# A change to a kernel

A Trainium2 kernel in raw Bass for eight cores. Each change is traced through the code before it is run; then its result is given, and at the end why.

## The inputs

From the reference program:

~~~python
kernel_name = 'mk_seq_preln_d1_jaxref_r2_bf8abe'
_drawn_inputs = setup_inputs
def setup_inputs(seed: int=0):
    np.random.seed(seed)
    _w = jnp.asarray
    def _L0_attn_setup():
        import jax, jax.numpy as jnp
        import numpy as np
        import math
        B, T, E, H = (4, 1024, 512, 16)
        D = E // H
        rng = jax.random.key(seed)
        k1, k2, k3, k4, k5 = jax.random.split(rng, 5)
        scale_w = 1.0 / math.sqrt(E)
        return {'query': jax.random.normal(k1, (B, T, E), jnp.float32), 'key': jax.random.normal(k2, (B, T, E), jnp.float32), 'value': jax.random.normal(k3, (B, T, E), jnp.float32), 'in_proj_weight': jax.random.normal(k4, (3 * E, E), jnp.float32) * scale_w, 'out_proj_weight': jax.random.normal(k5, (E, E), jnp.float32) * scale_w}
    _L0_attn_in = _L0_attn_setup()
    def _L0_ffn_setup():
        import jax, jax.numpy as jnp
        import numpy as np
        from jax import lax
        T, B, I, M, O = (128, 64, 512, 512, 512)
        def _xavier(key, shape):
            fan_out, fan_in = shape
            limit = float(np.sqrt(6.0 / (fan_in + fan_out)))
            return jax.random.uniform(key, shape, jnp.float32, -limit, limit)
        key = jax.random.key(seed)
        ks = jax.random.split(key, 9)
        x = jax.random.normal(ks[0], (T, B, I), jnp.float32)
        return {'x': x, 'wf': _xavier(ks[1], (M, I)), 'uf': _xavier(ks[2], (M, M)), 'bf': jnp.zeros((M,), jnp.float32), 'wi': _xavier(ks[3], (M, I)), 'ui': _xavier(ks[4], (M, M)), 'bi': jnp.zeros((M,), jnp.float32), 'wc': _xavier(ks[5], (M, I)), 'uc': _xavier(ks[6], (M, M)), 'bc': jnp.zeros((M,), jnp.float32), 'wo': _xavier(ks[7], (O, I)), 'uo': _xavier(ks[8], (O, M)), 'bo': jnp.zeros((O,), jnp.float32), 'in_c': jnp.zeros((M,), jnp.float32)}
    _L0_ffn_in = _L0_ffn_setup()
    _d = {'L0_attn_query': _L0_attn_in['query'], 'L0_attn_key': _L0_attn_in['key'], 'L0_attn_value': _L0_attn_in['value'], 'L0_attn_in_proj_weight': _L0_attn_in['in_proj_weight'], 'L0_attn_out_proj_weight': _L0_attn_in['out_proj_weight'], 'L0_ffn_wf': _L0_ffn_in['wf'], 'L0_ffn_uf': _L0_ffn_in['uf'], 'L0_ffn_bf': _L0_ffn_in['bf'], 'L0_ffn_wi': _L0_ffn_in['wi'], 'L0_ffn_ui': _L0_ffn_in['ui'], 'L0_ffn_bi': _L0_ffn_in['bi'], 'L0_ffn_wc': _L0_ffn_in['wc'], 'L0_ffn_uc': _L0_ffn_in['uc'], 'L0_ffn_bc': _L0_ffn_in['bc'], 'L0_ffn_wo': _L0_ffn_in['wo'], 'L0_ffn_uo': _L0_ffn_in['uo'], 'L0_ffn_bo': _L0_ffn_in['bo'], 'L0_ffn_in_c': _L0_ffn_in['in_c']}
    _x0 = _d['L0_attn_query']
    _d['L0_attn_query'] = jax.random.normal(jax.random.fold_in(jax.random.key(seed), 1), (8, 1024, 512), dtype=_x0.dtype)
    del _x0
    return _d
def setup_inputs(seed=0):
    import zlib
    import numpy as np
    out = dict(_drawn_inputs(seed))
    spreads = {'L0_ffn_bf': (0.0, 0.795),
     'L0_ffn_bi': (0.0, 0.713),
     'L0_ffn_bc': (0.0, 0.1),
     'L0_ffn_bo': (0.0, 0.1),
     'L0_ffn_in_c': (0.0, 0.8)}
    factors = {}
    for name, (base, spread) in spreads.items():
        noise = np.random.default_rng([zlib.crc32(name.encode()), seed]).standard_normal(out[name].shape)
        drawn = base * np.exp(spread * noise) if base else spread * noise
        out[name] = jnp.asarray(drawn.astype(out[name].dtype))
    for name, factor in factors.items():
        out[name] = (out[name] * factor).astype(out[name].dtype)
    return out
~~~

## The kernel

This version passes the check below. Parts that the changes do not touch are left out, as marked.

~~~python
from contextlib import ExitStack
import numpy as np
import concourse.bass as bass
from concourse import mybir
ALU = mybir.AluOpType
ACT = mybir.ActivationFunctionType
AX_X = mybir.AxisListType.X
F32 = mybir.dt.float32
F16 = mybir.dt.float16
BF16 = mybir.dt.bfloat16
U32 = mybir.dt.uint32
CORES = 8
P = 128
B, T, E = 8, 1024, 512
H, D = 16, 32
NQ = T // CORES
TT = T // P
OWN = NQ // TT
EC = E // P
HG = P // D
NG = H // HG
GROUPS = B * NG
UNITS = TT
HALF = T // 2
HL = 2
PASSES = ((0, 0), (0, 1), (1, 0))
MAX_PIECES = (("early", 0), ("early", 2), ("late", 0), ("early", 1), ("early", 3), ("late", 1))
NMAX = len(MAX_PIECES)
MAX_AT = {1: (0,), 2: (1,), 3: (2,), 4: (3, 4), 5: (5,)}
LATE = slice(P // 2, P)
VW = 2 * D + 1
GATES = 3
LN_EPS = 1e-5
EXPONENT = 0x7F800000
W_TOP = 4.0
FF_TOP = 4096.0
SHIFT_ROW = 32768.0
MASKED = -3.0e38
K_SLOTS = 3
LAG = 3
WORK, MAXB, SCB, PVB = 0, 3, 5, 7
WORK_BANKS = MAXB - WORK
FF_ORDER = ("wo", "wf", "wi", "uf", "ui", "wc", "uc", "uo")
FF = len(FF_ORDER)
OF_STATE = [int(name[0] == "u") for name in FF_ORDER]
PIECES = FF * EC
STACK_DMAS = 3 * HG
TOPS_AT, TOPS_SKIP, SPLITS_AT, SCALE_LATER = (1, 6, 7), ((1, 1), (2, 1)), (0, 6), 3
ROUNDS = ((0, 1), (1, 2), (2, 3), (3, 5))
# ... lines 50 to 55 stand in the diff
KEYS_AT = {0: ((0, 0), (0, 1)), 1: ((1, 0),), 2: ((1, 1),)}
VALUES_AT = {3: ((0, 0),), 4: ((0, 1),), 5: ((1, 0),), 6: ((1, 1),)}
STATS_AT, MOMENTS_OUT_AT, MOMENTS_IN_AT, CHUNKS_AT = (-9, -8, -1, 0), 2, 6, (12, 14, 20, 28)
LOAD_FIRST_AT, LOAD_AFTER = (2, 4), 6
CHUNK_STAGES = ((0, "center"), (3, "scale"), (4, "chunk_high"), (5, "remainder"))
THIRD_STATS_AT, THIRD_LATER, THIRD_CHUNKS_AT = (6, 7, 9, 10), 8, (17, 19, 25, 27)
SECOND_AT = {-2: (("center", 0), ("scale", 0), ("center", 1), ("center", 3)),
             -1: (("chunk_high", 0), ("scale", 1), ("remainder", 0), ("center", 2)),
             0: (("chunk_high", 1), ("scale", 2), ("remainder", 1), ("scale", 3)), 1: (("chunk_high", 2), ("remainder", 2)),
             2: (("chunk_high", 3),), 3: (("remainder", 3), ("fill_ones", None))}
ENDING = {(6, 6): (("load_ff", 0),), (5, 6): (("load_ff", 1),), (4, 6): (("load_ff", 2),), (4, 3): tuple(("load_x2", b) for b in range(B - 2)),
          (3, 6): (("load_ff", 3),), (3, 5): (("output_x", 0),), (2, 0): (("output_x_copy", 0),),
          (2, 2): (("output_x", 1), ("output_x_copy", 1)), (2, 3): (("output_x", 2), ("output_x_copy", 2), ("load_x2", B - 2)),
          (2, 5): (("output_x", 3), ("output_x_copy", 3)), (1, 0): (("output_x", 4), ("output_x_copy", 4)),
          (1, 1): (("output_x", 5), ("output_x_copy", 5)), (1, 2): (("output_x", 6), ("output_x_copy", 6)), (1, 3): (("state_start",),), (1, 4): (("gate_x", 0, 0),),
          (1, 5): (("gate_x", 0, 1),)}
def unit_index(n, u):
    return n * UNITS + u
def normalisation():
    at = {}
    def put(unit, *step):
        at.setdefault(unit, []).append(step)
    for b in range(2, B):
        start = (b - 2) * NG * UNITS
        later = start + (THIRD_LATER if b == 2 else 0)
        chunks = THIRD_CHUNKS_AT if b == 2 else CHUNKS_AT
        for pair, unit in enumerate(THIRD_STATS_AT if b == 2 else STATS_AT):
            put(start + unit, "token_stats", b, pair)
        put(later + MOMENTS_OUT_AT, "token_moments", b)
        put(later + MOMENTS_IN_AT, "moments_in", b)
        for e, first in enumerate(chunks):
            put(start + (LOAD_FIRST_AT[e] if e < 2 else chunks[e - 2] + LOAD_AFTER), "load_chunk", b, e)
            for after, stage in CHUNK_STAGES:
                put(start + first + after, stage, b, e)
    return at
def timeline():
    steps = []
    def add(*step):
        steps.append(step)
# ... lines 95 to 158 left out
    for t in range(TT):
        if t:
            add("values_low", 0, t - 1)
        if t == 7:
            add("max_parts", 0)
        second_batch(t - TT)
        for part in range(2):
            add("values_in", 0, t, part)
        if t == TT - 1:
            add("max_rows", 0)
        if t == 0:
            add("keys_low", 1, 1)
        if t == 1:
            add("keys_stack", 1)
            add("weight_rows", 3)
            add("weight_split", 3)
        if t == 3:
            add("weight_low", 3)
        if 4 <= t <= 6:
            add("max_chunk", 0, 2 * (t - 4))
            add("max_chunk", 0, 2 * (t - 4) + 1)
    add("values_low", 0, TT - 1)
    later = normalisation()
    tops, splits, lows = list(range(PIECES)), list(range(PIECES)), []
    for n in range(GROUPS):
        b, g = divmod(n, NG)
        for u in range(UNITS):
            if u == UNITS - 1 and n + 1 < GROUPS:
                add("max_rows", n + 1)
            if u or n + 2 >= GROUPS:
                add("scores", n, u)
            else:
                add("keys", n + 2, *KEYS_AT[0][0])
                add("scores", n, u)
            if u == 6 and n + 1 < GROUPS:
# ... lines 194 to 201 stand in the diff
            if (n, u) == (GROUPS - 3, 3):
                add("keys_low", GROUPS - 1, 1)
            for step in maxima[:1]:
                add(*step)
            if n + 2 < GROUPS:
                for half, part in KEYS_AT.get(u, ())[0 if u else 1:]:
                    add("keys", n + 2, half, part)
            if b + 1 < B:
                for k, part in VALUES_AT.get(u, ()):
                    add("values_in", b + 1, 2 * g + k, part)
                if (g, u) == (0, 7):
                    add("queries", b + 1)
            for step in maxima[1:]:
                add(*step)
            if u in (1, 3) and n + 2 < GROUPS and (n, u) != (GROUPS - 3, 3):
# ... lines 217 to 222 stand in the diff
                if b and (g, u) == at:
                    add(stage, b - 1)
            if u >= LAG:
                add("values", n, u - LAG)
            elif n:
                add("values", n - 1, u - LAG + UNITS)
                if u == LAG - 1:
                    add("heads_copy", n - 1)
            if lows:
                add("piece_low", lows.pop(0))
            if tops and u in TOPS_AT and (n, u) not in TOPS_SKIP:
                add("piece_top", tops.pop(0))
                if not tops:
                    add("piece_reduce")
                    scale_at = unit_index(n, u) + SCALE_LATER
            elif not tops and unit_index(n, u) == scale_at - 2:
                add("piece_turn")
            elif not tops and unit_index(n, u) == scale_at - 1:
                add("piece_row")
            elif not tops and unit_index(n, u) == scale_at:
                add("piece_scale")
            elif splits and not tops and unit_index(n, u) > scale_at and u in SPLITS_AT:
                add("piece_high", splits[0])
                lows.append(splits.pop(0))
            for step in ENDING.get((GROUPS - n, u), ()):
                add(*step)
    for u in range(UNITS - LAG, UNITS):
        add("values", GROUPS - 1, u)
    add("heads_copy", GROUPS - 1)
    last_tail = [(stage, B - 1) for stage in TAIL]
    def beside(t, count):
        for _ in range(count):
            if t == 0:
                add(*last_tail.pop(0))
# ... lines 257 to 296 left out
def build(nc, a):
    with ExitStack() as ctx:
# ... lines 299 to 301 left out
        def sem(name):
            return ctx.enter_context(nc.semaphore(name))
        def slots(name, count=2):
            return [sem(f"{name}{s}") for s in range(count)]
# ... lines 306 to 308 left out
        x1_dram = scratch("x1_dram", (B, P, E), F32)
# ... lines 310 to 341 left out
        x1 = sb("x1", [P, E], F32)
# ... lines 343 to 388 left out
        zx_slots = [ks[:, slot * HG * T:slot * HG * T + B * E].bitcast(F32).rearrange("p (b e) -> p b e", b=B // 2)
                    for slot in ((GROUPS - 3) % K_SLOTS, (GROUPS - 2) % K_SLOTS)]
        zx = [zx_slots[b // (B // 2)][:, b % (B // 2)] for b in range(B)]
        x1_all = pt[:, 0:2 * B * E].bitcast(F32).rearrange("p (b e) -> p b e", b=B)
        c_parts = kstage[:, :].rearrange("p (s l e q) -> p s l e q", s=2, l=HL, e=EC)
        gates = xs[:, 0:2 * GATES * NQ].rearrange("p (s g q) -> p s g q", s=2, g=GATES)
        fc, ig, total = (xs[:, (2 * GATES + i) * NQ:(2 * GATES + i + 1) * NQ] for i in range(3))
        c = xs[:, (2 * GATES + 3) * NQ:(2 * GATES + 3 + EC) * NQ].rearrange("p (e q) -> p e q", e=EC)
        bo_row, state = piece[:, 0:E], piece[:, E:2 * E]
        pre = xt[:, 0:2 * E].rearrange("p (s e) -> p s e", s=2)
        h_out = xt[:, 2 * E:4 * E].rearrange("p (s e) -> p s e", s=2)
        ps = ctx.enter_context(nc.psum_tensor("ps", [P, 8, E], F32))
        made, mask_loaded, masks_made, misc_loaded = sem("made"), sem("mask_loaded"), sem("masks_made"), sem("misc_loaded")
        own = sem("own")
        xs_first_loaded, xt_first_loaded = slots("xs_first_loaded", TT // 2), slots("xt_first_loaded", EC)
        mean_turned, first_shifted = sem("mean_turned"), sem("first_shifted")
        first_normed, first_high, first_low, first_turned = sem("first_normed"), sem("first_high"), slots("first_low"), slots("first_turned")
        xs_loaded, stats_done, var_done, eps_added = slots("xs_loaded"), sem("stats_done"), sem("var_done"), sem("eps_added")
        moments_done, moments_stored, moments_loaded = sem("moments_done"), sem("moments_stored"), sem("moments_loaded")
        xt_loaded, centered, scaled = slots("xt_loaded"), sem("centered"), sem("scaled")
        xn_high, xn_done = sem("xn_high"), sem("xn_done")
        w_loaded, w_top, w_all, w_scaled = slots("w_loaded", 4), sem("w_top"), sem("w_all"), sem("w_scaled")
        w_turned, w_row = sem("w_turned"), sem("w_row")
        w_in_place, w_high, w_done = sem("w_in_place"), sem("w_high"), sem("w_done")
        work_ready = sem("work_ready")
        k_high, k_done, k_stacked = sem("k_high"), sem("k_done"), sem("k_stacked")
        q_high, q_done, q_stacked = sem("q_high"), sem("q_done"), sem("q_stacked")
        v_high, v_done = sem("v_high"), sem("v_done")
        max_ready, max_read, max_split, max_in = sem("max_ready"), sem("max_read"), sem("max_split"), sem("max_in")
        scores_ready, exp_done, p_done, values_done = sem("scores_ready"), sem("exp_done"), sem("p_done"), sem("values_done")
        heads_copied, heads_normed = sem("heads_copied"), sem("heads_normed")
        parts_high, parts_done, turned_done = sem("parts_high"), sem("parts_done"), sem("turned_done")
        own_loaded, x1_done, x1_stored = sem("own_loaded"), sem("x1_done"), sem("x1_stored")
        var2_done, eps2_added, rstd2_done, x2_normed, x2_stored = sem("var2_done"), sem("eps2_added"), sem("rstd2_done"), sem("x2_normed"), sem("x2_stored")
        piece_loaded, piece_topped = slots("piece_loaded"), sem("piece_topped")
        ff_topped, ff_rowed, ff_scaled = sem("ff_topped"), sem("ff_rowed"), sem("ff_scaled")
        piece_high, piece_done, piece_stored = sem("piece_high"), sem("piece_done"), slots("piece_stored")
        w_gates_loaded, u_gates_loaded = slots("w_gates_loaded", GATES), slots("u_gates_loaded", GATES)
        w_out_loaded, u_out_loaded = sem("w_out_loaded"), sem("u_out_loaded")
        x2_loaded, x1_loaded = slots("x2_loaded", B), sem("x1_loaded")
# ... lines 429 to 435 stand in the diff
            return ps[:, bank_of(use), :]
        def tokens_at(b, pair):
            return xs_first[:, 2 * pair:2 * pair + 2] if b < 2 else xs_v[:, pair % 2]
        def chunk_at(b, e):
            return xt_second[:, e - 2] if b == 1 and e >= 2 else xt_v[:, e % 2]
        def by_gpsimd(i):
            return i > 0
        def shared(b):
            return b == 1
        def chunk_index(b, e):
            return (b - 1) * EC + e
        def turned_tile(t):
            return work(USE["first_turn", t]).bitcast(F16).rearrange("p (l e t) -> p l e t", l=HL, e=EC)
        def run(stages):
            for stage, *at in TIMELINE:
                if stage in stages:
                    stages[stage](*at)
        def values_until(n):
            return n * UNITS
        block = ctx.enter_context(nc.Block())
        @block.sync
        def _(sp):
            def load_tokens(b, pair):
                if b == 1:
                    for s in range(2):
                        sp.wait_ge(first_low[s], pair + 1)
                elif b and (b, pair) >= (2, 2):
                    sp.wait_ge(stats_done, b * TT + 2 * (pair - 1))
                tokens = a["x_nat"][b]
                if b == 0:
                    tokens = tokens.rearrange("p t e -> (p t) e").rearrange("(t p) e -> p t e", p=P)
                sp.dma_start(tokens_at(b, pair), tokens[:, 2 * pair:2 * pair + 2, :]
                             ).then_inc(xs_first_loaded[pair] if b < 2 else xs_loaded[pair % 2], 16)
            def load_chunk(b, e):
# ... lines 470 to 520 left out
                             moments_dram[b].rearrange("r t -> (r t)").partition_broadcast(P)).then_inc(moments_loaded, 16)
            def keys_low(n, half):
                if half == 0:
                    return
                sp.wait_ge(k_done, 2 * n + 2)
                if n >= K_SLOTS:
                    sp.wait_ge(scores_ready, unit_index(n - K_SLOTS + 1, 0))
                elif n == K_SLOTS - 1:
                    sp.wait_ge(w_done, 3)
                for h in range(HG):
                    for r, l in enumerate((0, 0)):
                        sp.dma_start(ks_v[r * D:(r + 1) * D, n % K_SLOTS, h], kstage_v[h * D:(h + 1) * D, l]
                                     ).then_inc(k_stacked, 16)
            def queries_low(b):
                sp.wait_ge(q_done, b + 1)
                if b >= 2:
                    sp.wait_ge(scores_ready, unit_index((b - 1) * NG, 0))
                for r, l in enumerate((0, 1, 0)):
                    for h in range(HG):
                        sp.dma_start(qs[r * D:(r + 1) * D, b % 2, :, h], qstage[h * D:(h + 1) * D, l]
                                     ).then_inc(q_stacked, 16)
            def masks():
                sp.wait_ge(masks_made, 2)
                load_piece(0)
                load_piece(1)
            def piece_top(i):
                load_piece(i + 2)
            def piece_low(i):
                sp.wait_ge(piece_done, i + 1)
                sp.dma_start(ff_dram[i // EC, :, :, i % EC, :], piece_parts[:, i % 2]).then_inc(piece_stored[i % 2], 16)
                if PIECES + i + 2 < 2 * PIECES:
                    load_piece(PIECES + i + 2)
            def heads_norm(b):
                if b:
                    sp.wait_ge(x1_done, b)
# ... lines 556 to 562 stand in the diff
            def load_ff(part):
                def load(name, place, loaded):
                    matrix = FF_ORDER.index(name)
                    for s in range(2):
                        sp.wait_ge(piece_stored[s], 16 * (matrix + 1) * EC // 2)
                    sp.dma_start(place, ff_dram[matrix]).then_inc(loaded, 16)
                if part == 0:
                    sp.wait_ge(scaled, chunk_index(B, 0))
                    load("wo", w_out2, w_out_loaded)
                    sp.wait_ge(work_ready, USE["keys", (B - 1) * NG - 1, 1] + 1)
                    sp.wait_ge(work_ready, USE["values_in", B - 2, TT - 1] + 1)
                    load("wf", w_gates[0], w_gates_loaded[0])
                if part == 1:
                    load("wi", w_gates[1], w_gates_loaded[1])
                    sp.wait_ge(work_ready, USE["queries", B - 1] + 1)
                    load("uf", u_gates[0], u_gates_loaded[0])
                if part == 2:
                    sp.wait_ge(work_ready, USE["values_in", B - 1, TT - 1] + 1)
                    load("ui", u_gates[1], u_gates_loaded[1])
                if part == 3:
                    sp.wait_ge(work_ready, USE["keys", GROUPS - 1, 1] + 1)
                    load("wc", w_gates[2], w_gates_loaded[2])
                    load("uc", u_gates[2], u_gates_loaded[2])
                    load("uo", u_out2, u_out_loaded)
                    sp.wait_ge(piece_done, PIECES)
                    sp.dma_start(bo_row, a["bo"].partition_broadcast(P)).then_inc(bo_loaded, 16)
            def load_x2(b):
                sp.wait_ge(values_done, values_until(GROUPS - NG))
                sp.wait_ge(x2_stored, 16 * (b + 1))
                sp.dma_start(x2[:, b].rearrange("p l e q -> p (l e q)"), x2_dram[b]).then_inc(x2_loaded[b], 16)
# ... lines 593 to 601 stand in the diff
                 "moments_in": moments_in, "load_chunk": load_chunk, "keys_low": keys_low,
# ... lines 603 to 609 stand in the diff
                if use < WORK_BANKS:
                    return
                stage, *at = FILLED_BY[use - WORK_BANKS]
                if stage == "first_turn":
                    pe.wait_ge(first_turned[at[0] % 2], at[0] // 2 + 1)
                if stage == "keys":
                    pe.wait_ge(k_done, 2 * at[0] + at[1] + 1)
                if stage == "queries":
                    pe.wait_ge(q_done, at[0] + 1)
                if stage == "values_in":
                    pe.wait_ge(v_done, at[0] * TT + at[1] + 1)
                if stage == "max_rows":
                    pe.wait_ge(max_in, at[0] + 1)
                if stage == "heads_turn":
                    pe.wait_ge(turned_done, 2 * at[0] + 1)
                if stage == "project_out":
                    pe.wait_ge(x1_done, at[0] + 1)
                if stage == "ln2_turn":
                    pe.wait_ge(turned_done, 2 * at[0] + 2)
                if stage == "output_x":
                    pe.wait_ge(zx_done, at[0] + 1)
                if stage == "piece_turn":
                    pe.wait_ge(ff_rowed, 1)
                if stage == "piece_scale":
                    pe.wait_ge(ff_scaled, 1)
            def weight_rows(r):
                first, last = ROUNDS[r]
                pe.wait_ge(made, MADE_FIRST)
                pe.wait_ge(w_top, r + 1)
                for i in range(first, last):
                    turned_top = nc.tensor.matmul(ps[0:1, PVB, (i - first) * P:(i - first + 1) * P], tops16[:, i:i + 1], identb[:, :],
                                                  start=i == first, stop=i == last - 1, skip_group_check=True)
                turned_top.then_inc(w_turned, 1)
                pe.wait_ge(w_row, r + 1)
# ... lines 644 to 761 left out
            def values(n, u):
# ... lines 763 to 776 left out
                last.then_inc(values_done, 1)
# ... lines 778 to 794 left out
            def gate_x(t, m):
                if t == 0:
                    if MAXB + m < SCB:
                        pe.wait_ge(max_read, GROUPS * NMAX)
                    else:
                        pe.wait_ge(exp_done, GROUPS * UNITS)
# ... lines 801 to 841 left out
        def _(act):
# ... lines 843 to 894 left out
            def values_in(b, t, part):
# ... lines 896 to 899 left out
                if b >= 2 and t == 0:
                    act.wait_ge(values_done, values_until((b - 1) * NG))
# ... lines 902 to 920 left out
            def scores(n, u):
# ... lines 922 to 925 left out
                if n:
                    act.wait_ge(values_done, count - UNITS + 1)
# ... lines 928 to 935 left out
            def heads_copy(n):
                b, g = divmod(n, NG)
                act.wait_ge(values_done, values_until(n + 1))
# ... lines 939 to 953 left out
            def turn(use):
                filled(use)
                nc.scalar.activation(turned[:, :, :, :].rearrange("p l e q -> p (l e q)"), work(use).bitcast(F16), ACT.Copy
                                     ).then_inc(turned_done, 1)
            def heads_turn(b):
                if b:
                    act.wait_ge(x2_stored, 16 * b)
                turn(USE["heads_turn", b])
            def ln2_turn(b):
                act.wait_ge(x1_done, b + 1)
                turn(USE["ln2_turn", b])
            def piece_high_part(i):
                k = PIECES + i
                act.wait_ge(ff_scaled, 1)
                act.wait_ge(piece_loaded[k % 2], 16 * (k // 2 + 1))
                if i >= 2:
                    act.wait_ge(piece_stored[i % 2], 16 * (i // 2))
                which = OF_STATE[i // EC]
                nc.scalar.activation(piece_parts[:, i % 2, 0], piece_v[:, k % 2], ACT.Copy,
                                     scale=ff_scale[:, which:which + 1]).then_inc(piece_high, 1)
            def gate_c(t, m):
                count = t * EC + m
                act.wait_ge(z_ready, count + 1)
                if count >= 2:
                    act.wait_ge(c_done, EC + count - 1)
                for g in range(GATES):
                    last = nc.scalar.activation(gates[:, count % 2, g], ps[:, MAXB + m, g * NQ:(g + 1) * NQ], ACT.Tanh,
                                                bias=gate_bias[:, g, m:m + 1], scale=gate_scale[:, g:g + 1])
                last.then_inc(gates_done, 1)
            def output_x_copy(b):
                use = USE["output_x", b]
                filled(use)
                if b % (B // 2) == 0:
                    act.wait_ge(scores_ready, unit_index(GROUPS - 2 + b // (B // 2), 0))
# ... lines 988 to 996 stand in the diff
                 "heads_high": heads_high, "ln2_high": ln2_high, "heads_turn": heads_turn, "ln2_turn": ln2_turn,
                 "piece_high": piece_high_part, "gate_c": gate_c, "output_x_copy": output_x_copy, "output": output})
        @block.gpsimd
        def _(pool):
            def constants():
                nc.gpsimd.memset(eps[:, :], LN_EPS).then_inc(made, 1)
                nc.gpsimd.memset(power[:, :], -0.5).then_inc(made, 1)
                nc.gpsimd.memset(shift_first[:, :], -1.0).then_inc(mean_turned, 1)
                nc.gpsimd.memset(ident16[:, :], 0.0).then_inc(made, 1)
                nc.gpsimd.memset(identb[:, :], 0.0).then_inc(made, 1)
                nc.gpsimd.memset(mparts[:, :, :], 0.0).then_inc(made, 1)
                nc.gpsimd.memset(ones_row[:, :], 1.0).then_inc(made, 1)
                nc.gpsimd.memset(warm[:, :], 1.0).then_inc(made, 1)
                pool.wait_ge(made, 7)
                for tile in (ident16, identb):
                    nc.gpsimd.affine_select(out=tile[:, :], in_=tile[:, :], compare_op=ALU.not_equal, fill=1.0, base=0,
                                            pattern=[[-1, P]], channel_multiplier=1).then_inc(made, 1)
                nc.gpsimd.tensor_tensor(warm[:, :], warm[:, :], power[:, 0:1], ALU.pow).then_inc(made, 1)
                shift_rows(0)
            def shift_rows(slot):
                pool.wait_ge(made, MADE_SHIFTS[slot] - 1)
                if slot == 1:
                    pool.wait_ge(first_shifted, 2)
                if slot == 2:
                    pool.wait_ge(moments_done, 3)
                    pool.wait_ge(w_done, 3)
                nc.gpsimd.memset(ks_v[3 * D:P, slot], SHIFT_ROW).then_inc(made, 1)
                pool.wait_ge(made, MADE_SHIFTS[slot])
            def fill_probabilities():
                pool.wait_ge(stats_done, 2 * TT)
                nc.gpsimd.memset(pt[:, :].bitcast(F32), 0.0).then_inc(made, 1)
            def fill_ones(b):
                if b == 0:
                    pool.wait_ge(work_ready, USE["first_turn", TT - 1] + 1)
# ... lines 1031 to 1051 left out
                    pool.wait_ge(w_done, i)
                    nc.gpsimd.tensor_tensor(w_parts[i][:, 1], w_raw[i], w_parts[i][:, 0], ALU.subtract).then_inc(w_done, 1)
            def token_moments_(b):
                pool.wait_ge(var_done, b + 2)
                pool.wait_ge(made, MADE_FIRST)
                nc.gpsimd.tensor_tensor(var_eps[:, :], token_moments[:, 1], eps[:, :], ALU.add).then_inc(eps_added, 1)
                pool.wait_ge(eps_added, b + 2)
                nc.gpsimd.tensor_tensor(token_moments[:, 1], var_eps[:, :], power[:, :], ALU.pow).then_inc(moments_done, 1)
            def center(b, e):
                if shared(b):
                    if e % 2 == 0:
                        return
                    pool.wait_ge(xt_first_loaded[e], 16)
                else:
                    pool.wait_ge(xt_loaded[e % 2], 16 * ((b - 2) * EC // 2 + e // 2 + 1))
                pool.wait_ge(moments_loaded, 16 * b)
                nc.gpsimd.tensor_tensor(chunk_at(b, e), chunk_at(b, e), moments_v[:, 0], ALU.subtract).then_inc(centered, 1)
            def remainder(b, e):
                k = chunk_index(b, e)
                if shared(b) and e % 2:
                    return
                pool.wait_ge(xn_high, k + 1)
                if k and (shared(b) or shared(b - 1)):
                    pool.wait_ge(xn_done, k)
                nc.gpsimd.tensor_tensor(xn_v[:, b % 2, 1, e], chunk_at(b, e), xn_v[:, b % 2, 0, e], ALU.subtract
                                        ).then_inc(xn_done, 1)
            def scores(n, u):
                count = unit_index(n, u)
                pool.wait_ge(exp_done, count + 1)
                nc.gpsimd.tensor_tensor(pt_v[:, u, 1, :, u * OWN:NQ], p32[:, count % 2, :, 0:NQ - u * OWN],
                                        pt_v[:, u, 0, :, u * OWN:NQ], ALU.subtract).then_inc(p_done, 1)
            def ln2_stats(b):
                pool.wait_ge(var2_done, b + 1)
                nc.gpsimd.tensor_tensor(var2_eps[:, :], mean_var2[:, 1:2], eps[:, 0:1], ALU.add).then_inc(eps2_added, 1)
# ... lines 1086 to 1096 stand in the diff
                 "token_moments": token_moments_, "center": center, "remainder": remainder, "scores": scores,
                 "ln2_stats": ln2_stats, "output": output})
        @block.vector
        def _(dve):
            links = [0]
            def after(instruction):
                instruction.then_inc(own, 1)
                links[0] += 1
                dve.wait_ge(own, links[0])
            def filled(use):
                dve.wait_ge(work_ready, use + 1)
            def power_of_two(out, value, least):
                after(nc.vector.tensor_scalar(out, value, least, None, ALU.max))
                after(nc.vector.tensor_scalar(out.bitcast(U32), out.bitcast(U32), EXPONENT, None, ALU.bitwise_and))
            def token_stats(b, pair):
                if b < 2:
                    dve.wait_ge(xs_first_loaded[pair], 16 * (b + 1))
                else:
                    dve.wait_ge(xs_loaded[pair % 2], 16 * ((b - 2) * TT // 4 + pair // 2 + 1))
                for j in range(2):
                    nc.vector.bn_stats(stats[:, 2 * pair + j], tokens_at(b, pair)[:, j]).then_inc(stats_done, 1)
            def moments_of(first, last):
                for t in range(first, last):
                    aggregated = nc.vector.bn_aggr(token_moments[:, :, t], stats[:, t])
                aggregated.then_inc(var_done, 1)
            def token_moments_(b):
                dve.wait_ge(stats_done, TT * (b + 1))
                if b > 1:
                    dve.wait_ge(moments_stored, 16 * (b - 1))
                moments_of(0, TT)
            def first_moments(half):
                dve.wait_ge(stats_done, (half + 1) * TT // 2)
                moments_of(half * TT // 2, (half + 1) * TT // 2)
            def first_low_(t):
# ... lines 1131 to 1204 left out
            def values_low(b, t):
# ... lines 1206 to 1248 left out
            def add_own(b):
# ... lines 1250 to 1252 left out
                if b:
                    dve.wait_ge(x1_stored, 16 * b)
                    dve.wait_ge(x2_normed, b)
                nc.vector.scalar_tensor_tensor(x1[:, :], work(use), y_scale[:, 0:1], x_own[:, :], ALU.mult, ALU.add
                                               ).then_inc(x1_done, 1)
            def ln2_stats(b):
                dve.wait_ge(x1_done, b + 1)
                after(nc.vector.bn_stats(stats2[:, :], x1[:, :]))
                nc.vector.bn_aggr(mean_var2[:, :], stats2[:, :]).then_inc(var2_done, 1)
            def ln2_apply(b):
                dve.wait_ge(rstd2_done, b + 1)
                dve.wait_ge(parts_done, 2 * b + 1)
                nc.vector.tensor_scalar(normed[:, :], x1[:, :], mean_var2[:, 0:1], rstd2[:, 0:1], ALU.subtract, ALU.mult
# ... lines 1266 to 1287 left out
                    after(nc.vector.tensor_scalar(gate_scale[:, g:g + 1], ff_inv[:, :], SIGMOID_HALF[g], None, ALU.mult))
                after(nc.vector.reciprocal(ff_scale[:, 0:1], ff_inv[:, :]))
                nc.vector.tensor_tensor(ff_scale[:, 1:2], ff_scale[:, 0:1], inv[:, 4:5], ALU.mult).then_inc(ff_scaled, 1)
                dve.wait_ge(ff_scaled, 1)
            def piece_low(i):
                k = PIECES + i
                which = OF_STATE[i // EC]
                dve.wait_ge(piece_high, i + 1)
                nc.vector.scalar_tensor_tensor(piece_parts[:, i % 2, 1], piece_v[:, k % 2], ff_scale[:, which:which + 1],
                                               piece_parts[:, i % 2, 0], ALU.mult, ALU.subtract).then_inc(piece_done, 1)
            def state_parts(m, slot):
                after(nc.vector.tensor_scalar(c_parts[:, slot, 0, m], c[:, m], scale[:, 4:5], None, ALU.mult))
                nc.vector.scalar_tensor_tensor(c_parts[:, slot, 1, m], c[:, m], scale[:, 4:5], c_parts[:, slot, 0, m],
                                               ALU.mult, ALU.subtract).then_inc(c_done, 1)
            def state_start():
                dve.wait_ge(k_stacked, 16 * STACK_DMAS * GROUPS)
                for m in range(EC):
                    after(nc.vector.tensor_copy(c[:, m], c_start[:, m:m + 1].broadcast_to([P, NQ])))
                    state_parts(m, 0)
            def gate_c(t, m):
                count = t * EC + m
                dve.wait_ge(gates_done, count + 1)
                forget, take_in, cell = (gates[:, count % 2, g] for g in range(GATES))
                after(nc.vector.scalar_tensor_tensor(fc, forget, 1.0, c[:, m], ALU.add, ALU.mult))
                after(nc.vector.scalar_tensor_tensor(ig, take_in, 1.0, cell, ALU.add, ALU.mult))
                after(nc.vector.tensor_tensor(total, fc, ig, ALU.add))
                after(nc.vector.tensor_scalar(c[:, m], total, 0.5, None, ALU.mult))
                state_parts(m, (t + 1) % 2)
            def output_c():
                use = USE["output_c",]
                filled(use)
                dve.wait_ge(bo_loaded, 16)
                nc.vector.scalar_tensor_tensor(state, work(use), ff_inv[:, 0:1], bo_row, ALU.mult, ALU.add
                                               ).then_inc(state_done, 1)
                dve.wait_ge(state_done, 1)
# ... lines 1323 to 1336 stand in the diff
            run({"first_moments": first_moments, "first_low": first_low_,
                 "first_copy": first_copy, "token_stats": token_stats, "token_moments": token_moments_,
                 "weight_tops": weight_tops, "weight_rows": weight_rows, "weight_split": weight_split, "weight_low": weight_low, "center": center,
                 "scale": scale_chunk, "remainder": remainder, "queries_low": queries_low, "keys_low": keys_low,
                 "values_low": values_low,
                 "max_chunk": max_chunk, "max_parts": max_parts, "heads_norm": heads_norm, "heads_low": heads_low,
                 "ln2_low": ln2_low, "add_own": add_own, "ln2_stats": ln2_stats, "ln2_apply": ln2_apply,
                 "piece_top": piece_top, "piece_reduce": piece_reduce, "piece_row": piece_row, "piece_scale": piece_scale,
                 "piece_low": piece_low, "state_start": state_start, "gate_c": gate_c, "output_c": output_c, "output": output})
def masks(core):
    own = np.arange(OWN) * CORES + core
    tile = np.concatenate([own, np.setdiff1d(np.arange(P), own)])
    order = (np.arange(TT)[:, None] * P + tile).reshape(-1)
    mask_q = np.where(order[None, :] > (np.arange(NQ) * CORES + core)[:, None], MASKED, 0.0).astype(np.float32)
    late = NQ // 2 + np.arange(NQ) % (NQ // 2)
    mask_q[:, HALF:] = mask_q[late, HALF:]
    mask_t = np.where(tile[:, None] > own[None, :], MASKED, 0.0).astype(np.float32)
    return order, mask_q, np.repeat(mask_t[:, None, :], HG, axis=1)
def kernel(L0_attn_query, L0_attn_key, L0_attn_value, L0_attn_in_proj_weight, L0_attn_out_proj_weight, L0_ffn_wf,
           L0_ffn_uf, L0_ffn_bf, L0_ffn_wi, L0_ffn_ui, L0_ffn_bi, L0_ffn_wc, L0_ffn_uc, L0_ffn_bc, L0_ffn_wo,
           L0_ffn_uo, L0_ffn_bo, L0_ffn_in_c):
    import concourse.bacc as bacc
    from concourse.bass_utils import run_bass_kernel_spmd
    x = np.asarray(L0_attn_query)
    w_q, w_k, w_v = np.asarray(L0_attn_in_proj_weight).reshape(3, E, E)
    def chunks(w):
        return np.asarray(w).T.reshape(EC, P, E)
    def columns(vector):
        return np.asarray(vector).reshape(EC, P).T
    w_att = np.ascontiguousarray(np.stack([chunks(w) for w in (w_k, w_q, w_v, L0_attn_out_proj_weight)]).transpose(0, 2, 1, 3))
    matrices = {"wf": L0_ffn_wf, "uf": L0_ffn_uf, "wi": L0_ffn_wi, "ui": L0_ffn_ui, "wc": L0_ffn_wc, "uc": L0_ffn_uc,
                "wo": L0_ffn_wo, "uo": L0_ffn_uo}
    w_ff = np.ascontiguousarray(np.stack([chunks(matrices[name]) for name in FF_ORDER]))
    bias = np.ascontiguousarray(np.stack([columns(v) for v in (L0_ffn_bf, L0_ffn_bi, L0_ffn_bc)], axis=1))
    shared = {"w_att": w_att, "w_ff": w_ff, "bias": bias, "c_start": np.ascontiguousarray(columns(L0_ffn_in_c)),
# ... lines 1372 to 1390 left out
~~~

## The check

Each version is built for the chip and then run in the instruction-level simulator with its race detector on. The run must end, and the outputs must be finite and agree with the reference within bounds. A version can fail by a data race, a semaphore race, a deadlock, NaN or inf, wrong values, a read of memory that it has not written, or a refusal by the build. The simulator fills memory that was never written with NaN and refuses most reads of bytes that still belong to an earlier tile. The race detector takes semaphore waits and drains, with what follows from them, as order. Queue order serves between TensorE's matmuls and transposes, except in the row-tile case below; on another engine it does not order a compute instruction's write after an earlier compute instruction's read, whatever the distance. It also counts as data races, when nothing orders them, two engines on one PSUM bank and 32-partition quadrant, reads included; two matmuls from different row tiles of one tiling mode into one bank and quadrant; and two Pool instructions in which different Q7 cores both read or both write the same 16 partitions, the cores being counted from each operand's start partition. A wait on an engine's compute instruction covers its earlier compute instructions. Most reads of SBUF or PSUM bytes last written under another tensor's name are refused, padding included.

## Change 1, to the kernel above

~~~diff
--- before.py
+++ after.py
@@ -50,6 +50,7 @@
 MADE_FIRST, MADE_SHIFTS, MADE_ONES, MADE_ZEROS, MADE_ALL = 9, (11, 12, 14), 13, 15, 16
 SPREAD = 2 * P
 SIGMOID_HALF = (0.5, 0.5, 1.0)
+ADDED_BY_DMA = 3
 TAIL = {"heads_norm": (0, 6), "heads_high": (0, 7), "heads_low": (1, 0), "heads_turn": (1, 1), "project_out": (1, 2),
         "add_own": (1, 6), "ln2_stats": (1, 7), "ln2_apply": (2, 0), "ln2_high": (2, 0), "ln2_low": (2, 1),
         "ln2_turn": (2, 3)}
@@ -194,8 +195,6 @@
                 add("max_parts", n + 1)
             if n == 0:
                 second_batch(u)
-            if u in (5, 7) and b + 1 < B:
-                add("values_low", b + 1, 2 * g + u // 6)
             for step in later.get(unit_index(n, u), ()):
                 add(*step)
             maxima = [("max_chunk", n + 1, k) for k in MAX_AT.get(u, ())] if n + 1 < GROUPS else []
@@ -217,6 +216,8 @@
                 add("keys_low", n + 2, u // 2)
             if u == 4 and n + 2 < GROUPS:
                 add("keys_stack", n + 2)
+            if u in (5, 7) and b + 1 < B:
+                add("values_low", b + 1, 2 * g + u // 6)
             if (g, u) == (1, 0) and b + 1 < B:
                 add("queries_low", b + 1)
             for stage, at in TAIL.items():
@@ -429,7 +430,7 @@
         bo_loaded = sem("bo_loaded")
         z_ready, gates_done, c_done, zx_done = sem("z_ready"), sem("gates_done"), sem("c_done"), sem("zx_done")
         state_done, pre_done, h_done = sem("state_done"), sem("pre_done"), sem("h_done")
-        out_done, out_stored = slots("out_done"), sem("out_stored")
+        out_done, out_stored, out_added = sem("out_done"), sem("out_stored"), sem("out_added")
         def bank_of(use):
             return WORK + use % WORK_BANKS
         def work(use):
@@ -556,7 +557,7 @@
                 sp.dma_start(x_own[:, :], a["x_own"][b]).then_inc(own_loaded, 16)
             def add_own(b):
                 sp.wait_ge(x1_done, b + 1)
-                sp.dma_start(x1_dram[b], x1[:, :]).then_inc(x1_stored, 16)
+                sp.dma_start(a["out"][b] if b < ADDED_BY_DMA else x1_dram[b], x1[:, :]).then_inc(x1_stored, 16)
             def ln2_turn(b):
                 sp.wait_ge(turned_done, 2 * b + 2)
                 sp.dma_start(x2_dram[b], turned[:, :, :, :].rearrange("p l e q -> p (l e q)")).then_inc(x2_stored, 16)
@@ -593,9 +594,11 @@
                 if b == B - 1:
                     sp.wait_ge(values_done, values_until(GROUPS))
                     sp.wait_ge(x1_stored, 16 * B)
-                    sp.dma_start(x1_all, x1_dram.rearrange("b p e -> p b e")).then_inc(x1_loaded, 16)
+                    sp.dma_start(x1_all[:, ADDED_BY_DMA:], x1_dram[ADDED_BY_DMA:].rearrange("b p e -> p b e")).then_inc(x1_loaded, 16)
             def output(b):
-                sp.wait_ge(out_done[b % 2], b // 2 + 1)
+                if b < ADDED_BY_DMA:
+                    return
+                sp.wait_ge(out_done, b - ADDED_BY_DMA + 1)
                 sp.dma_start(a["out"][b], x1_all[:, b]).then_inc(out_stored, 16)
             run({"first_loads": first_loads, "first_low": first_low_, "weight_low": weight_low,
                  "second_loads": second_loads, "token_stats": token_stats, "token_moments": moments_out,
@@ -603,7 +606,8 @@
                  "queries_low": queries_low, "masks": masks, "piece_top": piece_top, "piece_low": piece_low,
                  "heads_norm": heads_norm, "add_own": add_own,
                  "ln2_turn": ln2_turn, "load_ff": load_ff, "load_x2": load_x2, "output": output})
-            sp.wait_ge(out_stored, 16 * B)
+            sp.wait_ge(out_stored, 16 * (B - ADDED_BY_DMA))
+            sp.wait_ge(out_added, 16 * ADDED_BY_DMA)
         @block.tensor
         def _(pe):
             def take(use):
@@ -988,9 +992,11 @@
                 nc.scalar.activation(zx[b], work(use), ACT.Copy).then_inc(zx_done, 1)
             def output(b):
                 act.wait_ge(pre_done, b + 1)
-                if b >= 2:
-                    act.wait_ge(out_done[b % 2], b // 2)
-                nc.scalar.activation(h_out[:, b % 2], pre[:, b % 2], ACT.Tanh).then_inc(h_done, 1)
+                if b == 0:
+                    act.wait_ge(values_done, values_until(GROUPS))
+                if b >= ADDED_BY_DMA + 2:
+                    act.wait_ge(out_done, b - ADDED_BY_DMA - 1)
+                nc.scalar.activation(x1_all[:, b] if b < ADDED_BY_DMA else h_out[:, b % 2], pre[:, b % 2], ACT.Tanh).then_inc(h_done, 1)
             run({"masks": masks, "keys_stack": keys_stack, "first_normalise": first_normalise, "first_high": first_high_, "first_copy": first_copy,
                  "weight_split": weight_split, "chunk_high": chunk_high, "queries": queries, "keys": keys,
                  "values_in": values_in, "max_rows": max_rows, "scores": scores, "heads_copy": heads_copy,
@@ -1086,11 +1092,11 @@
                 pool.wait_ge(eps2_added, b + 1)
                 nc.gpsimd.tensor_tensor(rstd2[:, :], var2_eps[:, :], power[:, 0:1], ALU.pow).then_inc(rstd2_done, 1)
             def output(b):
-                if b % 2:
+                if b >= ADDED_BY_DMA:
                     return
-                pool.wait_ge(x1_loaded, 16)
+                pool.wait_ge(x1_stored, 16 * (b + 1))
                 pool.wait_ge(h_done, b + 1)
-                nc.gpsimd.tensor_tensor(x1_all[:, b], x1_all[:, b], h_out[:, b % 2], ALU.add).then_inc(out_done[0], 1)
+                nc.gpsimd.dma_start(a["out"][b], x1_all[:, b], accum_op=ALU.add).then_inc(out_added, 16)
             run({"constants": constants, "first_moments": first_moments,
                  "fill_probabilities": fill_probabilities, "fill_ones": fill_ones, "weight_low": weight_low,
                  "shift_rows": shift_rows,
@@ -1323,14 +1329,14 @@
             def add_residual(b):
                 dve.wait_ge(x1_loaded, 16)
                 dve.wait_ge(h_done, b + 1)
-                nc.vector.tensor_tensor(x1_all[:, b], x1_all[:, b], h_out[:, b % 2], ALU.add).then_inc(out_done[1], 1)
+                nc.vector.tensor_tensor(x1_all[:, b], x1_all[:, b], h_out[:, b % 2], ALU.add).then_inc(out_done, 1)
             def output(b):
                 dve.wait_ge(zx_done, b + 1)
                 if b >= 2:
                     dve.wait_ge(h_done, b - 1)
                 nc.vector.scalar_tensor_tensor(pre[:, b % 2], zx[b], ff_inv[:, 0:1], state, ALU.mult, ALU.add
                                                ).then_inc(pre_done, 1)
-                if b and b % 2 == 0:
+                if b > ADDED_BY_DMA:
                     add_residual(b - 1)
                 if b == B - 1:
                     add_residual(b)
~~~

### Trace

1. The diff, hunk by hunk:
- `ADDED_BY_DMA = 3` is new.
- `values_low` in `timeline` moves from before the `later` steps to after `keys_stack`, in units 5 and 7.
- `out_done` becomes one semaphore instead of two slots, and `out_added` is new.
- SP `add_own` stores x1 to `a["out"][b]` for b below 3.
- SP `load_x2(B - 1)` loads only batches 3 to 7 into `x1_all`.
- SP `output` skips b below 3, and the final waits are 80 and 48.
- ACT `output` writes `x1_all[:, b]` for b below 3, otherwise `h_out`.
- Pool `output` issues an accumulating DMA for b below 3 and does nothing else.
- DVE `output` does every residual from 3 to 7.

2. Could the move of `values_low` make a cycle? Only DVE names it in the printed run lists. In a full group, PE takes work banks in this order: keys half 0 (u=0), keys half 1 (u=1), values k=0 (u=3), values k=1 (u=5), max_rows (u=7), and for g=0 queries (u=7). `take` waits on the use three back.
- g=0: max_rows waits on keys half 1. Queries wait on values k=0, whose `v_done` comes from DVE at u=5.
- The keys at u=0 of g=1 wait on values k=1, drained by DVE at u=7.
- g=1 adds heads_turn and project_out, so max_rows waits on project_out, which `add_own` at u=6 releases.
- g=2: ln2_turn comes in unit 3, before part 1 of values k=0, so max_rows at u=7 waits on ln2_turn, released by ACT in unit 3.

Each release stays in an earlier unit than its wait, or on steps that do not depend on the waiter.

3. What now sits in front of `values_low` on DVE? At u=5 it is `max_chunk(n+1, 5)`, as `MAX_AT[5]` is `(5,)`. In PE order `maxima[:1]` precedes the values_in of that unit, so PE can deliver that maximum before it needs any bank that the delayed drain frees. At u=7 there is no max_chunk. The `later` steps (center, scale, stats) depend on loads, moments and Pool on the printed lines, not on `v_done` of this tile. Piece uses make later takes wait on more recent uses: in group 11 max_rows at u=7 waits on values k=0, again released at u=5. The body of DVE `values_low` is left out, but its own waits move with it. No cycle shows.

4. Does the early store to `out` race with the next x1? DVE `add_own(b)` waits `x1_stored >= 16*b` before it overwrites x1, and SP waits `x1_done >= b+1` before each store. Store 1 can be issued only after x1_done 2, which needs x1_stored 16. Two of these DMAs are therefore never in flight together, and the wait at 16, 32 or 48 names a fully landed DMA. The Trainium skill's page "DMA: Bandwidth & Descriptors" warns about a semaphore shared by DMAs in flight; here the chain closes that. The shape agrees: x1 is [P, E], and `a["out"][b]` took `x1_all[:, b]`, also [P, E].

5. Who reads `x1_dram[0:3]`, now unwritten? The only printed reader is the load, and it starts at `x1_dram[ADDED_BY_DMA:]`. Destination `x1_all[:, 3:]` is [128, 5, 512], and the source rearranges from [5, 128, 512] to the same. `x1_stored >= 128` still covers all eight stores, the five to `x1_dram` included. Nothing unwritten is read.

6. ACT now writes `x1_all[:, 0..2]`, the first 6 KiB per partition of `pt`. Are earlier accesses of `pt` finished? Pool writes the low probabilities and reads the high ones, then increments `p_done`. PE values consume them and increment `values_done`. The body of PE `values` is left out, but these are its operands. ACT waits `values_done >= values_until(GROUPS)` = 32*8 = 256 at b=0, which is the same level that SP has before its load. Batches 1 and 2 follow on the same queue after that wait. The SP load touches slots 3 to 7 only, so it is disjoint. PE reaches 256 by itself, since its last values steps precede the output phase. No race is found on these bytes.

7. The `h_out` ring for b=3..7: slots 1, 0, 1, 0, 1.
- b=3 and b=4 are first uses and wait on nothing in `out_done`.
- b=5 waits `out_done >= 1`, residual 3, the reader of slot 1.
- b=6 waits 2, residual 4, slot 0.
- b=7 waits 3, residual 5, slot 1.

The earlier bytes of `xt` were taken over at output(0) before and are taken over later now. `pre_done` still precedes them. The ring holds.

8. DVE order. `if b > ADDED_BY_DMA` gives residual 3 at b=4, residual 4 at b=5, residual 5 at b=6, and residuals 6 and 7 at b=7: five in all. At b=6 DVE writes pre 6, then waits `h_done >= 6` for residual 5. ACT output(5) needs pre_done 6 and out_done 1, both given earlier. At b=7 DVE needs h_done 6 for pre, then 7. ACT output(6) needs pre_done 7 and out_done 2, both reached. ACT output(7) needs pre_done 8, issued before residual 6, and out_done 3 from b=6. There is no deadlock. `pre[b % 2]` is still guarded by `h_done >= b - 1`, also at b=2..4.

9. `out_done` now has one incrementer, DVE. SP output(3) waits 1 and output(7) waits 5, one per residual in order. The final `out_stored` is 16*5 = 80. `out_added` receives 3*16 = 48, and the only wait is for the full 48, so overlapping Pool DMAs cannot satisfy it early. Semaphore total: one slot dropped, one name added, no growth.

10. Is the accumulating DMA legal and ordered? The same Trainium skill page ties accumulation to the GpSimd queue and says that nothing protects the destination bytes between its read and its write. The base in `out[b]` has landed by `x1_stored >= 16*(b+1)`, and the SBUF source is complete by `h_done >= b+1`. The three destinations are different rows, SP skips them, and each row names its elements once. Both sides are fp32, 128 rows of 512 elements, below the 2048-element CCE limit. No PSUM operand appears. Each element becomes x1 + tanh, the sum the old addition gave, and it occurs once.

11. Does removing Pool's even additions leave batches 4 and 6 without a residual? Step 8 lists both on DVE, each under `x1_loaded >= 16` and `h_done`. Nothing later writes `x1_all[:, 0..2]` while the accumulating DMAs read it.

12. Weighing. No fault follows from the printed lines. The riskiest new access is Pool's read-modify-write of `a["out"][b]`, closed by `pool.wait_ge(x1_stored, 16 * (b + 1))` on the base and by `h_done` on the source. Next is ACT's write over `pt`, closed by the wait at 256. What remains open is how the builder takes `accum_op` and the unseen bodies of `values_low` and `values`. The forecast is that this version passes.

Verdict before the run: it passes the check (chance of passing: 84 in 100).

### Result

The version passed the check.

## Why change 1 passed

A near version failed with a semaphore race:

~~~text
SemaphoreRace: SP (I-966) increments semaphore 213:out_stored from 48 to 64 and is not ordered after Pool (I-16585)'s wait for it >= 48, which can be met by Pool (I-14304) (incremented it to 16), Pool (I-14307) (incremented it to 32), Pool (I-14310) (incremented it to 48) and also by Pool (I-14307) (incremented it to 32), Pool (I-14310) (incremented it to 48) and this update: on hardware the wait may pass after either.
~~~

From that version to this one:

~~~diff
--- before.py
+++ after.py
@@ -431,5 +431,5 @@
         z_ready, gates_done, c_done, zx_done = sem("z_ready"), sem("gates_done"), sem("c_done"), sem("zx_done")
         state_done, pre_done, h_done = sem("state_done"), sem("pre_done"), sem("h_done")
-        out_done, out_stored = sem("out_done"), sem("out_stored")
+        out_done, out_stored, out_added = sem("out_done"), sem("out_stored"), sem("out_added")
         def bank_of(use):
             return WORK + use % WORK_BANKS
@@ -607,5 +607,6 @@
                  "heads_norm": heads_norm, "add_own": add_own,
                  "ln2_turn": ln2_turn, "load_ff": load_ff, "load_x2": load_x2, "output": output})
-            sp.wait_ge(out_stored, 16 * B)
+            sp.wait_ge(out_stored, 16 * (B - ADDED_BY_DMA))
+            sp.wait_ge(out_added, 16 * ADDED_BY_DMA)
         @block.tensor
         def _(pe):
@@ -1096,5 +1097,5 @@
                 pool.wait_ge(x1_stored, 16 * (b + 1))
                 pool.wait_ge(h_done, b + 1)
-                nc.gpsimd.dma_start(a["out"][b], x1_all[:, b], accum_op=ALU.add).then_inc(out_stored, 16)
+                nc.gpsimd.dma_start(a["out"][b], x1_all[:, b], accum_op=ALU.add).then_inc(out_added, 16)
             run({"constants": constants, "first_moments": first_moments,
                  "fill_probabilities": fill_probabilities, "fill_ones": fill_ones, "weight_low": weight_low,
~~~

The place most easily broken is completion counting: two queues now finish `out`. SP's five stores, b = 3..7, increment `out_stored` to 80. Pool's three accumulating DMAs increment `out_added` to 48, and SP ends with `sp.wait_ge(out_stored, 16 * (B - ADDED_BY_DMA))` and `sp.wait_ge(out_added, 16 * ADDED_BY_DMA)`.

In the near version Pool's DMA also did `.then_inc(out_stored, 16)`. The message names a Pool wait for `out_stored` >= 48, which no printed line writes; likely the builder adds it for Pool's own DMAs. Pool's three increments can meet it, but so can two of them plus SP's increment, so it no longer proves that all three landed. The rule behind the message: an increment that can stand in for another must be ordered after the wait or after the increments that the wait counts. With `out_added`, only Pool's three increments exist, and all three are needed to reach 48. The Trainium skill's "DMA: Bandwidth & Descriptors" gives the chip side: DMAs in flight on one semaphore can fill each other's count.

The data is ordered separately: `pool.wait_ge(x1_stored, 16 * (b + 1))` lands the base before the accumulate, and `pool.wait_ge(h_done, b + 1)` completes its source.

The trace in hindsight. The forecast was right. Step 9 decided it: `out_added` gets 3*16 = 48 and `out_stored` 5*16 = 80, each from one queue. Its phrase "the only wait is for the full 48" holds for the printed lines. The near version's message shows an unprinted Pool wait for 48 on the semaphore of Pool's DMAs, so a second one on `out_added` is likely; it needs the full 48 too. Step 4 named the hazard of sharing one semaphore for `x1_stored`; the trace did not state it for SP and Pool on `out_stored`. Step 10 rightly ordered the accumulate after its base. Steps 2, 3 and 6 rested partly on the left-out bodies of `values_low` and `values`; the pass settles these and the builder's acceptance of `accum_op` for the check. A chip was not run.

To carry over. When a change moves part of a DMA stream to another issuing queue, check that each wait on its completion semaphore, including one seen only in a message, can be met only by the DMAs that it stands for; where a wait can also be met by others, giving each queue's unordered stream its own semaphore, waited for only at its full count, cures it.
